# A change to a kernel

A Trainium2 kernel in Tile. Each change is traced through the code before it is run; then its result is given, and at the end why.

## The inputs

From the reference program:

~~~python
kernel_name = 'mk_decoder_postln_d4_seqx_r8_d4c26f'
~~~

The reference program's inputs, by name, type and shape:

~~~text
x: float32 [64, 64, 256]
ctx_2048: float32 [64, 64, 256]
mask_1xSxS2_ff0: float32 [1, 64, 64]
L0_attn_q_w: float32 [256, 256]
L0_attn_q_b: float32 [256]
L0_attn_k_w: float32 [16, 256]
L0_attn_k_b: float32 [16]
L0_attn_v_w: float32 [16, 256]
L0_attn_v_b: float32 [16]
L0_attn_o_w: float32 [256, 256]
L0_attn_o_b: float32 [256]
L0_ffn_wq_gate: int32 [704, 256]
L0_ffn_s_gate: float32 [704]
L0_ffn_wq_up: int32 [704, 256]
L0_ffn_s_up: float32 [704]
L0_ffn_wq_down: int32 [256, 704]
L0_ffn_s_down: float32 [256]
L1_attn_Wq: float32 [256, 2048]
L1_attn_bq: float32 [2048]
L1_attn_Wk: float32 [256, 128]
L1_attn_bk: float32 [128]
L1_attn_Wv: float32 [256, 128]
L1_attn_bv: float32 [128]
L1_attn_Wo: float32 [2048, 256]
L1_attn_bo: float32 [256]
L1_xattn_gamma: float32 []
L1_ffn_W_g: float32 [1024, 256]
L1_ffn_W_u: float32 [1024, 256]
L1_ffn_W_d: float32 [256, 1024]
L2_attn_w_qkv: float32 [768, 256]
L2_attn_w_swiglu: float32 [2048, 256]
L2_attn_w_out: float32 [256, 1024]
L2_xattn_w: float32 [256]
L2_xattn_u: float32 [256]
L2_ffn_weight: bfloat16 [256, 256]
L2_ffn_bias: bfloat16 [256]
L3_attn_Wq: float32 [256, 2048]
L3_attn_Wk: float32 [256, 2048]
L3_attn_Wv: float32 [256, 2048]
L3_attn_Wproj: float32 [2048, 256]
L3_attn_q_rms_w: float32 [128]
L3_attn_k_rms_w: float32 [128]
L3_attn_subln_w: float32 [128]
L3_xattn_Wq: float32 [256, 2048]
L3_xattn_bq: float32 [2048]
L3_xattn_Wk: float32 [256, 512]
L3_xattn_bk: float32 [512]
L3_xattn_Wv: float32 [256, 512]
L3_xattn_bv: float32 [512]
L3_xattn_Wo: float32 [2048, 256]
L3_xattn_qn_w: float32 [128]
L3_xattn_kn_w: float32 [128]
L3_ffn_w_fc: float32 [1024, 256]
L3_ffn_w_proj: float32 [256, 1024]
~~~

## The kernel

This version passes the check below. Parts that the changes do not touch are left out, as marked.

~~~python
import math
from contextlib import ExitStack
import concourse.bass as bass
import concourse.tile as tile
from concourse import bass_isa, mybir
from concourse.masks import make_identity
from concourse._compat import with_exitstack
F32 = mybir.dt.float32
BF16 = mybir.dt.bfloat16
FP8 = mybir.dt.float8e4
I32 = mybir.dt.int32
AF = mybir.ActivationFunctionType
ALU = mybir.AluOpType
AX = mybir.AxisListType
PSUM = bass.MemoryType.PSUM
P = 128
D = 256
S = 64
TG = 4
NTOK = TG * P
NEG = -1.0e30
NEG_INF = -1.0e38
ROUND = 12582912.0
WCOLS = 2048
LAYERS = 12
class Decoder:
    def __init__(self, ctx, tc, ins, out):
        self.ctx, self.tc, self.nc = ctx, tc, tc.nc
        self.ins, self.out = ins, out
        self.n_groups = ins["x"].shape[0] // NTOK
        self.turn = 0
    def pool(self, ctx, name, bufs=2, **kw):
        return ctx.enter_context(self.tc.tile_pool(name=name, bufs=bufs, **kw))
    def copy(self, out, in_):
        self.turn ^= 1
        if self.turn:
            self.nc.scalar.copy(out, in_)
        else:
            self.nc.vector.tensor_copy(out, in_)
    def bank(self, name, tag="mm", bufs=4):
        return self.psum.tile([P, 512], F32, tag=tag, name=name, bufs=bufs)
    def small(self, n, tag, bufs=6):
        return self.smallp.tile([P, n], F32, tag=tag, name=tag, bufs=bufs)
    def rsqrt(self, out, in_, scale, eps):
        nc = self.nc
        nc.vector.tensor_scalar(out, in_, scale, eps, ALU.mult, ALU.add)
        n = out.shape[-1]
        nc.gpsimd.tensor_tensor(out, out, self.neg_half[:, :n], ALU.pow)
    def transpose4(self, in_blocks, name):
        ps = self.bank(name, tag="tr", bufs=2)
        for j, blk in enumerate(in_blocks):
            self.nc.tensor.transpose(ps[:, j * P : (j + 1) * P], blk, self.ident)
        return ps
    def transposed(self, src, pool, tag, bufs=None):
        xt = pool.tile([P, 2, NTOK], F32, tag=tag, name=tag, bufs=bufs)
        for c in range(2):
            ps = self.transpose4([src[:, t, c * P : (c + 1) * P] for t in range(TG)], tag)
            self.copy(xt[:, c, :], ps)
        return xt
    def mean_rstd(self, src, n_tiles, eps):
        nc = self.nc
        n = src.shape[-1]
        parts = (n + 511) // 512
        st = self.smallp.tile([P, n_tiles, 6 * parts], F32, tag="bnst", name="bnst", bufs=4)
        mv = self.smallp.tile([P, n_tiles, 2], F32, tag="bnmv", name="bnmv", bufs=4)
        for t in range(n_tiles):
            for i in range(parts):
                nc.vector.bn_stats(
                    st[:, t, 6 * i : 6 * i + 6], src[:, t, i * 512 : min(n, (i + 1) * 512)]
                )
            nc.vector.bn_aggr(mv[:, t, :], st[:, t, :])
        rstd = self.small(n_tiles, "rstd", bufs=4)
        self.rsqrt(rstd, mv[:, :, 1], 1.0, eps)
        return mv, rstd
    def layernorm(self, out, z, eps=1e-5):
        mv, rstd = self.mean_rstd(z, TG, eps)
        for t in range(TG):
            self.nc.vector.tensor_scalar(
                out[:, t, :], z[:, t, :], mv[:, t, 0:1], rstd[:, t : t + 1], ALU.subtract, ALU.mult
            )
    def softmax_rows(self, p, scores, n, scale, sums):
        nc = self.nc
        nb = self.small(n, "nb", bufs=8)
        nc.vector.tensor_reduce(nb, scores, AX.X, ALU.max, negate=True)
        if scale != 1.0:
            nc.vector.tensor_scalar_mul(nb, nb, scale)
        for i in range(n):
            nc.scalar.activation(
                p[:, i, :],
                scores[:, i, :],
                AF.Exp,
                bias=nb[:, i : i + 1],
                scale=scale,
                accum_out=sums[:, i : i + 1],
            )
    def pipeline(self, items, stages):
        state = {}
        for step in range(len(items) + len(stages) - 1):
            for s in reversed(range(len(stages))):
                i = step - s
                if 0 <= i < len(items):
                    state[i] = stages[s](*items[i], state.get(i))
                    if s == len(stages) - 1:
                        del state[i]
    def weight(self, name, dtype=F32):
        return self.ring.tile([P, WCOLS], dtype, tag="w", name=name)
    def load(self, out, in_):
        self.nc.sync.dma_start(out=out, in_=in_)
    def row(self, name, n, dtype=F32):
        t = self.const.tile([1, n], dtype, tag=name, name=name)
        self.load(t, self.ins[name])
        return t
    def column(self, name, n=1):
        t = self.const.tile([P, n], F32, tag=name, name=name)
        self.load(t, self.ins[name])
        return t
    def spread(self, pool, name, n, dtype=F32):
        t = pool.tile([P, n], dtype, tag=name, name=name)
        self.load(t, self.ins[name].broadcast_to([P, n]))
        return t
    def add_row(self, ps, row, start=False, stop=True):
        self.nc.tensor.matmul(ps, self.ones_row, row, start=start, stop=stop)
    def run(self, layers):
        tc, nc, ctx = self.tc, self.nc, self.ctx
        self.const = self.pool(ctx, "const", 1)
        self.smallp = self.pool(ctx, "small", 4)
        self.xpool = self.pool(ctx, "xpool", 1)
        self.ring = self.pool(ctx, "ring", 8)
        self.psum = self.pool(ctx, "psum", 2, space=PSUM)
        self.X, self.CT = [], []
        for g in range(self.n_groups):
            xg = self.xpool.tile([P, TG, D], F32, tag=f"x{g}", name=f"x{g}")
            self.load(xg, self.ins["x"][g * NTOK : (g + 1) * NTOK, :].rearrange("(t p) d -> p t d", p=P))
            self.X.append(xg)
        self.constants()
        for g in range(self.n_groups):
            ct = self.xpool.tile([P, 2, NTOK], F32, tag=f"ct{g}", name=f"ct{g}")
            self.load(
                ct, self.ins["ctxT"][:, g * NTOK : (g + 1) * NTOK].rearrange("(c p) n -> p c n", p=P)
            )
            self.CT.append(ct)
        steps = [
            self.l0_attn, self.l0_xattn, self.l0_ffn, self.l1_attn, self.l1_xattn, self.l1_ffn,
            self.l2_attn, self.l2_xattn, self.l2_ffn, self.l3_attn, self.l3_xattn, self.l3_ffn,
        ]
        for n in layers:
            with ExitStack() as lctx:
                steps[n](lctx)
        for g in range(self.n_groups):
            nc.sync.dma_start(
                out=self.out[g * NTOK : (g + 1) * NTOK, :].rearrange("(t p) d -> p t d", p=P), in_=self.X[g]
            )
    def constants(self):
        nc, const = self.nc, self.const
        def new(n, name):
            return const.tile([P, n], F32, tag=name, name=name)
        def keep(t, pattern, base, mult, fill):
            nc.gpsimd.affine_select(
                out=t, in_=t, pattern=pattern, compare_op=ALU.is_ge, fill=fill, base=base, channel_multiplier=mult
            )
        self.ident = new(P, "ident")
        make_identity(nc, self.ident)
        self.neg_half = new(32, "neg_half")
        nc.gpsimd.memset(self.neg_half, -0.5)
        self.ones_row = const.tile([1, P], F32, tag="ones_row", name="ones_row")
# ... lines 166 to 188 left out
        for r in range(4):
            rows = self.in8[r * 32 : (r + 1) * 32, :]
            keep(rows, [[-8, 4]], 0, 1, 0.0)
            keep(rows, [[8, 4]], 7, -1, 0.0)
    def l0_attn(self, ctx):
        nc, ins = self.nc, self.ins
# ... lines 195 to 199 left out
        for t, name in ((wq, "l0_qw"), (wk8, "l0_kw"), (wv, "l0_vw"), (wo, "l0_ow")):
            self.load(t, ins[name].rearrange("(c p) n -> p c n", p=P))
        qb, kb = self.column("l0_qb", 2), self.column("l0_kb")
        vb, ob = self.spread(self.const, "l0_vb", 16), self.row("l0_ob", D)
        wk = self.pool(ctx, "l0a", 2)
        groups = {}
        def prepare(g):
            xt = self.transposed(self.X[g], wk, "xt")
            qT = wk.tile([P, 2, NTOK], F32, tag="qT", name="qT")
            for h in range(2):
                ps = self.bank("q")
                for c in range(2):
                    nc.tensor.matmul(ps, wq[:, c, h * P : (h + 1) * P], xt[:, c, :], start=c == 0, stop=c == 1)
                nc.scalar.activation(qT[:, h, :], ps, AF.Identity, bias=qb[:, h : h + 1])
            kT = wk.tile([P, NTOK], F32, tag="kT", name="kT")
            ps = self.bank("k")
            for c in range(2):
                nc.tensor.matmul(ps, wk8[:, c, :], xt[:, c, :], start=c == 0, stop=c == 1)
            nc.scalar.activation(kT, ps, AF.Identity, bias=kb)
            vbd = wk.tile([P, 8, 32], F32, tag="vbd", name="vbd")
            nc.gpsimd.memset(vbd, 0.0)
            ps = self.bank("v")
            psv = ps[:, 0:128].rearrange("p (b d) -> p b d", b=8)
            for b in range(8):
                for r in range(2):
                    for c in range(2):
                        nc.tensor.matmul(
                            psv[r * S : (r + 1) * S, b, :],
                            xt[:, c, b * S : (b + 1) * S],
                            wv[:, c, :],
                            start=c == 0,
                            stop=c == 1,
                        )
            for r in range(2):
                rows = slice(r * S, (r + 1) * S)
                nc.vector.tensor_tensor(
                    vbd[rows, :, 16 * r : 16 * r + 16],
                    psv[rows],
                    vb[rows].unsqueeze(1).broadcast_to([S, 8, 16]),
                    ALU.add,
                )
            z = wk.tile([P, TG, D], F32, tag="z", name="z")
            groups[g] = (qT, kT, vbd, z)
        def scores(g, t, _):
            if t == 0:
                prepare(g)
            qT, kT, _, _ = groups[g]
            s = wk.tile([P, 16, S], F32, tag="s", name="s", bufs=3)
            kbd = []
            for b in (2 * t, 2 * t + 1):
                kk = wk.tile([P, 8, S], F32, tag="kbd", name="kbd", bufs=4)
                nc.gpsimd.tensor_tensor(
                    kk,
                    kT[:, b * S : (b + 1) * S].unsqueeze(1).broadcast_to([P, 8, S]),
                    self.in16.unsqueeze(2).broadcast_to([P, 8, S]),
                    ALU.mult,
                )
                kbd.append(kk)
            for h in range(2):
                ps = self.bank("s")
                for b in range(2):
                    at = t * P + b * S
                    nc.tensor.matmul(
                        ps[b * S : (b + 1) * S, :],
                        qT[:, h, at : at + S],
                        kbd[b].rearrange("p h k -> p (h k)"),
                        start=True,
                        stop=True,
                    )
                nc.vector.tensor_tensor(
                    s[:, 8 * h : 8 * h + 8, :],
                    ps.rearrange("p (h k) -> p h k", h=8),
                    self.causal64.unsqueeze(1).broadcast_to([P, 8, S]),
                    ALU.add,
                )
            mx = self.small(16, "mx16")
            nc.vector.tensor_reduce(mx, s, AX.X, ALU.max)
            nc.vector.tensor_tensor(s, s, mx.unsqueeze(2).broadcast_to([P, 16, S]), ALU.subtract)
            nc.scalar.activation(s, s, AF.Exp, scale=0.25)
            sm = self.small(16, "sm16")
            nc.vector.tensor_reduce(sm, s, AX.X, ALU.add)
            nc.vector.reciprocal(sm, sm)
            nc.gpsimd.tensor_tensor(s, s, sm.unsqueeze(2).broadcast_to([P, 16, S]), ALU.mult)
            return s
        def values(g, t, s):
            vbd = groups[g][2]
            pso = self.bank("ot")
            for h in range(2):
                pairs = [
                    s[:, 8 * h + 2 * j : 8 * h + 2 * j + 2, :].rearrange("p h k -> p (h k)") for j in range(4)
                ]
                ps = self.transpose4(pairs, "pt")
                pt = wk.tile([P, 4, P], F32, tag="pt", name="pt", bufs=3)
                self.copy(pt.rearrange("p j q -> p (j q)"), ps)
                for j in range(4):
                    for b in range(2):
                        nc.tensor.matmul(
                            pso[32 * j : 32 * j + 32, h * P + b * S : h * P + (b + 1) * S],
                            vbd[:, 2 * t + b, :],
                            pt[:, j, b * S : (b + 1) * S],
                            start=True,
                            stop=True,
                        )
            ot = wk.tile([P, 2, P], F32, tag="ot", name="ot", bufs=3)
            self.copy(ot.rearrange("p h q -> p (h q)"), pso[:, : 2 * P])
            return ot
        def output(g, t, ot):
            x, z = self.X[g], groups[g][3]
            ps = self.bank("o", tag="acc", bufs=2)
            for h in range(2):
                nc.tensor.matmul(ps[:, :D], ot[:, h, :], wo[:, h, :], start=h == 0, stop=False)
            self.add_row(ps[:, :D], ob)
            nc.vector.tensor_tensor(z[:, t, :], ps[:, :D], x[:, t, :], ALU.add)
            if t == TG - 1:
                self.layernorm(x, z)
                del groups[g]
        tiles = [(g, t) for g in range(self.n_groups) for t in range(TG)]
        self.pipeline(tiles, [scores, values, output])
    def context(self, pool, g):
        cn = pool.tile([P, TG, D], F32, tag="cn", name="cn")
        self.load(cn, self.ins["ctx"][g * NTOK : (g + 1) * NTOK, :].rearrange("(t p) d -> p t d", p=P))
        return cn
    def l0_xattn(self, ctx):
        nc = self.nc
        wk = self.pool(ctx, "l0x", 2)
        for g in range(self.n_groups):
            x, ct = self.X[g], self.CT[g]
            cn = self.context(wk, g)
            z = wk.tile([P, TG, D], F32, tag="z", name="z")
            for t in range(TG):
                pso = self.bank("o")
                for b in range(2):
# ... lines 332 to 341 left out
                    p = wk.tile([P, 2, D], F32, tag="p", name="p", bufs=3)
# ... lines 343 to 345 left out
                    vt = wk.tile([P, 2, S], F32, tag="vt", name="vt", bufs=3)
# ... lines 347 to 354 left out
    def gated(self, wk, xt, w_gate, w_up, n_hid):
        nc = self.nc
        hs = []
        for h0 in range(0, n_hid, P):
# ... lines 359 to 363 left out
            h = wk.tile([P, NTOK], F32, tag="hid", name="hid", bufs=10)
# ... lines 365 to 368 left out
    def down(self, hs, w_down, t):
        ps = self.bank("down", tag="acc", bufs=2)
        for i, (h, n) in enumerate(hs):
            self.nc.tensor.matmul(
                ps[:, :D], h[:n, t * P : (t + 1) * P], w_down(i, n), start=i == 0, stop=i == len(hs) - 1
            )
        return ps[:, :D]
    def l0_ffn(self, ctx):
        nc, ins = self.nc, self.ins
        wk = self.pool(ctx, "l0f", 2)
        HID = 704
        ws = []
        for name, scale, n, parts in (
            ("l0_wg", "l0_sg", HID, 2),
            ("l0_wu", "l0_su", HID, 2),
            ("l0_wd", "l0_sd", D, 6),
        ):
# ... lines 386 to 403 left out
        for g in range(self.n_groups):
# ... lines 405 to 409 left out
            z = wk.tile([P, TG, D], F32, tag="z", name="z")
# ... lines 411 to 414 left out
    def l1_attn(self, ctx):
        nc, ins = self.nc, self.ins
        DH = 128
        wk = self.pool(ctx, "l1a", 2)
# ... lines 419 to 425 left out
        for i in range(2):
            r = self.weight(f"l1_wo{i}")
            self.load(
                r.rearrange("p (h n) -> p h n", h=8),
                ins["l1_wo"][i * 8 * DH : (i + 1) * 8 * DH, :].rearrange("(h p) n -> p h n", p=P),
            )
            raw.append(r)
        half = wk.tile([P, D], F32, tag="half", name="half", bufs=1)
        nc.vector.tensor_reduce(wo, raw[0].rearrange("p (h n) -> p n h", h=8), AX.X, ALU.add)
        nc.vector.tensor_reduce(half, raw[1].rearrange("p (h n) -> p n h", h=8), AX.X, ALU.add)
        nc.vector.tensor_tensor(wo, wo, half, ALU.add)
        bk, bv = self.column("l1_bk"), self.column("l1_bv_col")
        bv_row, bo = self.row("l1_bv", DH), self.spread(self.const, "l1_bo", D)
        for g in range(self.n_groups):
            x = self.X[g]
            xt = self.transposed(x, wk, "xt")
            kT = wk.tile([P, NTOK], F32, tag="kT", name="kT")
            vT = wk.tile([P, NTOK], F32, tag="vT", name="vT")
            for t_, w_, b_ in ((kT, wkk, bk), (vT, wvv, bv)):
                ps = self.bank("kv")
                for c in range(2):
                    nc.tensor.matmul(ps, w_[:, c, :], xt[:, c, :], start=c == 0, stop=c == 1)
                nc.scalar.activation(t_, ps, AF.Identity, bias=b_)
            v = wk.tile([P, TG, DH], F32, tag="v", name="v")
            ps = self.bank("v")
            for t in range(TG):
                o = ps[:, t * P : (t + 1) * P]
                for c in range(2):
                    nc.tensor.matmul(o, xt[:, c, t * P : (t + 1) * P], wvv[:, c, :], start=c == 0, stop=False)
                self.add_row(o, bv_row)
            self.copy(v.rearrange("p t d -> p (t d)"), ps)
            ps = self.bank("s")
            for t in range(TG):
                cols = slice(t * P, (t + 1) * P)
                nc.tensor.matmul(ps[:, cols], vT[:, cols], kT[:, cols], start=True, stop=True)
            s = wk.tile([P, TG, P], F32, tag="s", name="s")
            nc.vector.tensor_tensor(
                s,
                ps.rearrange("p (t i) -> p t i", t=TG),
                self.same.unsqueeze(1).broadcast_to([P, TG, P]),
                ALU.add,
            )
            sm = self.small(TG, "sm4")
            self.softmax_rows(s, s, TG, 1.0 / DH, sm)
            nc.vector.reciprocal(sm, sm)
            pt = wk.tile([P, TG, P], F32, tag="pt", name="pt")
            self.copy(pt.rearrange("p t j -> p (t j)"), self.transpose4([s[:, t, :] for t in range(TG)], "pt"))
            ps = self.bank("ot")
            for t in range(TG):
                nc.tensor.matmul(ps[:, t * P : (t + 1) * P], v[:, t, :], pt[:, t, :], start=True, stop=True)
            ot = wk.tile([P, NTOK], F32, tag="ot", name="ot")
            self.copy(ot, ps)
            xb = wk.tile([P, TG, D], F32, tag="xb", name="xb")
            nc.gpsimd.tensor_tensor(xb, x, bo.unsqueeze(1).broadcast_to([P, TG, D]), ALU.add)
            z = wk.tile([P, TG, D], F32, tag="z", name="z")
            for t in range(TG):
                ps = self.bank("o", tag="acc", bufs=2)
                nc.tensor.matmul(ps[:, :D], ot[:, t * P : (t + 1) * P], wo, start=True, stop=True)
                nc.vector.scalar_tensor_tensor(
                    z[:, t, :], ps[:, :D], sm[:, t : t + 1], xb[:, t, :], ALU.mult, ALU.add
                )
            self.layernorm(x, z)
    def l1_xattn(self, ctx):
        nc = self.nc
        wk = self.pool(ctx, "l1x", 2)
        gamma = self.spread(self.const, "l1_gamma", 1)
        scale = 1.0 / math.sqrt(8.0)
        groups, tiles = {}, {}
        def prepare(g, t):
            cn, ct = groups[g][0], self.CT[g]
            ke = wk.tile([P, 4, D], F32, tag="ke", name="ke")
            nc.gpsimd.tensor_tensor(
                ke,
                cn[:, t, :].unsqueeze(1).broadcast_to([P, 4, D]),
                self.in8.unsqueeze(2).broadcast_to([P, 4, D]),
                ALU.mult,
            )
            ve = wk.tile([P, 2, 4, 4, 32], F32, tag="ve", name="ve")
            nc.gpsimd.memset(ve, 0.0)
            for lc in range(2):
                src = ct[:, lc, t * P : (t + 1) * P].rearrange("p (r c) -> p r c", r=4)
                for j in range(4):
                    nc.gpsimd.tensor_copy(ve[:, lc, :, j, 8 * j : 8 * j + 8], src[:, :, 8 * j : 8 * j + 8])
            return ke, ve, self.bank("ret", tag="acc", bufs=2)
        def scores(g, t, r, qc, pr, _):
            if (r, qc, pr) == (0, 0, 0):
                if t == 0:
                    groups[g] = (self.context(wk, g), wk.tile([P, TG, D], F32, tag="z", name="z"))
                tiles[g, t] = prepare(g, t)
            ke = tiles[g, t][0]
            rows = slice(32 * r, 32 * r + 32)
            ps = self.bank("s")
            nc.tensor.matmul(
                ps,
                self.X[g][rows, t, qc * P : (qc + 1) * P],
                ke[rows, 2 * pr : 2 * pr + 2, :].rearrange("p j l -> p (j l)"),
                start=True,
                stop=True,
            )
            p = wk.tile([P, 2, D], F32, tag="p", name="p", bufs=4)
            sm = self.small(2, "sm2")
            self.softmax_rows(p, ps.rearrange("p (j l) -> p j l", j=2), 2, scale, sm)
            nc.vector.reciprocal(sm, sm)
            nc.gpsimd.tensor_tensor(p, p, sm.unsqueeze(2).broadcast_to([P, 2, D]), ALU.mult)
            return p
        def turned(g, t, r, qc, pr, p):
            ps = self.transpose4([p[:, i, lc * P : (lc + 1) * P] for i in range(2) for lc in range(2)], "pt")
            pt = wk.tile([P, 4, P], F32, tag="pt", name="pt", bufs=4)
            self.copy(pt.rearrange("p j q -> p (j q)"), ps)
            return pt
        def values(g, t, r, qc, pr, pt):
            _, ve, ret = tiles[g, t]
            for i in range(2):
                for lc in range(2):
                    nc.tensor.matmul(
                        ret[32 * r : 32 * r + 32, qc * P : (qc + 1) * P],
                        ve[:, lc, r, 2 * pr + i, :],
                        pt[:, 2 * i + lc, :],
                        start=(pr, i, lc) == (0, 0, 0),
                        stop=(pr, i, lc) == (1, 1, 1),
                    )
            if (r, qc, pr) != (3, 1, 1):
                return
            x, z = self.X[g], groups[g][1]
            nc.vector.scalar_tensor_tensor(z[:, t, :], ret[:, :D], gamma[:, 0:1], x[:, t, :], ALU.mult, ALU.add)
            del tiles[g, t]
            if t == TG - 1:
                self.layernorm(x, z)
                del groups[g]
        units = [
            (g, t, r, qc, pr)
            for g in range(self.n_groups)
            for t in range(TG)
            for r in range(4)
            for qc in range(2)
            for pr in range(2)
        ]
        self.pipeline(units, [scores, turned, values])
    def quantized_rows(self, out, src, n_tiles, n, eps, work, levels):
        nc = self.nc
        mv, rstd = self.mean_rstd(src, n_tiles, eps)
        for t in range(n_tiles):
            nc.vector.tensor_scalar(
                work[:, t, :], src[:, t, :], mv[:, t, 0:1], rstd[:, t : t + 1], ALU.subtract, ALU.mult
            )
        am, s = self.small(n_tiles, "am"), self.small(n_tiles, "qs")
        nc.vector.tensor_reduce(am, work, AX.X, ALU.max, apply_absolute_value=True)
        nc.vector.reciprocal(s, am)
        nc.vector.tensor_scalar_mul(s, s, float(levels))
        nc.vector.tensor_scalar_mul(am, am, 1.0 / levels)
        for t in range(n_tiles):
            w, st, rt = work[:, t, :], s[:, t : t + 1], am[:, t : t + 1]
            if levels == 127:
                nc.vector.tensor_scalar(w, w, st, ROUND, ALU.mult, ALU.add)
                nc.vector.tensor_scalar(w, w, -ROUND, -128.0, ALU.add, ALU.max)
                nc.vector.tensor_scalar(out[:, t, :], w, 127.0, rt, ALU.min, ALU.mult)
            else:
                nc.vector.tensor_scalar(w, w, st, 128.0, ALU.mult, ALU.min)
                nc.vector.tensor_scalar(out[:, t, :], w, -128.0, rt, ALU.max, ALU.mult)
    def l1_ffn(self, ctx):
        nc, ins = self.nc, self.ins
        wk = self.pool(ctx, "l1f", 2)
        ws = []
        for name in ("l1_wg", "l1_wu", "l1_wd"):
            w = self.weight(name)
            n = ins[name].shape[1]
            self.load(w.rearrange("p (c n) -> p c n", n=n), ins[name].rearrange("(c p) n -> p c n", p=P))
            below = wk.tile([P, WCOLS], F32, tag="below", name="below", bufs=1)
            nc.gpsimd.tensor_scalar(below, w, 0.0, None, ALU.is_lt)
            nc.vector.scalar_tensor_tensor(w, w, 0.0, below, ALU.is_gt, ALU.subtract)
            ws.append(w.rearrange("p (c n) -> p c n", n=n))
        wg, wu, wd = ws
        for g in range(self.n_groups):
            x = self.X[g]
            xq = wk.tile([P, TG, D], F32, tag="xq", name="xq")
            self.quantized_rows(xq, x, TG, D, 1e-8, xq, 127)
            xt = self.transposed(xq, wk, "xt")
            hs = self.gated(
                wk, xt, lambda c, h, n: wg[:, c, h : h + n], lambda c, h, n: wu[:, c, h : h + n], 1024
            )
            z = wk.tile([P, TG, D], F32, tag="z", name="z")
            for t in range(TG):
                ps = self.down(hs, lambda i, n: wd[:, i, :], t)
                nc.vector.tensor_tensor(z[:, t, :], ps, x[:, t, :], ALU.add)
            self.layernorm(x, z)
    def l2_attn(self, ctx):
        nc, ins = self.nc, self.ins
        EPS = 1.1920929e-07
        wk = self.pool(ctx, "l2a", 2)
        wqkv = self.weight("l2_wqkv")[:, : 2 * 768].rearrange("p (c n) -> p c n", c=2)
        self.load(wqkv, ins["l2_wqkv"].rearrange("(c p) n -> p c n", p=P))
        wsg = []
        for c in range(2):
            w = self.weight(f"l2_wsg{c}")
            self.load(w, ins["l2_wsg"][c * P : (c + 1) * P, :])
            wsg.append(w)
        wout = self.weight("l2_wout").rearrange("p (c n) -> p c n", n=D)
        self.load(wout, ins["l2_wout"].rearrange("(c p) n -> p c n", p=P))
        for g in range(self.n_groups):
            x = self.X[g]
            sq = wk.tile([P, TG, D], F32, tag="sq", name="sq", bufs=1)
# ... lines 627 to 630 left out
            xr = wk.tile([P, TG, D], F32, tag="xr", name="xr", bufs=1)
# ... lines 632 to 634 left out
            y = wk.tile([P, TG, D], F32, tag="y", name="y", bufs=1)
            for t in range(TG):
# ... lines 637 to 644 left out
                sq2 = wk.tile([P, 2, D], F32, tag="sq2", name="sq2")
# ... lines 646 to 651 left out
                eq = wk.tile([P, D], F32, tag="eq", name="eq")
                nc.scalar.activation(eq, pqk[:, :D], AF.Exp, scale=s2[:, 0:1])
                wv = wk.tile([P, 2, D], F32, tag="wv", name="wv")
# ... lines 655 to 666 left out
            z = wk.tile([P, TG, D], F32, tag="z", name="z")
# ... lines 668 to 671 left out
    def l2_xattn(self, ctx):
        nc = self.nc
        wk = self.pool(ctx, "l2x", 2)
        w, u = self.column("l2_w", 2), self.column("l2_u", 2)
        NB = NTOK // S
        decay = wk.tile([P, 2, NB, S], F32, tag="decay", name="decay", bufs=1)
# ... lines 678 to 680 left out
        for g in range(self.n_groups):
            x, v = self.X[g], self.CT[g]
            k = self.transposed(x, wk, "xt")
            y = wk.tile([P, 2, NTOK], F32, tag="y", name="y", bufs=1)
            for c in range(2):
                kc, vc = k[:, c, :], v[:, c, :]
                o = wk.tile([P, NB, S], F32, tag="o", name="o")
# ... lines 688 to 691 left out
                op = wk.tile([P, NB, S], F32, tag="op", name="op")
# ... lines 693 to 695 left out
                uk = wk.tile([P, NTOK], F32, tag="uk", name="uk")
                nc.vector.tensor_scalar_add(uk, kc, u[:, c : c + 1])
                no = wk.tile([P, NTOK], F32, tag="no", name="no")
                nc.vector.tensor_tensor(no, opf, uk, ALU.max)
                e = wk.tile([P, 4, NTOK], F32, tag="e", name="e")
# ... lines 701 to 707 left out
                ev = wk.tile([P, 2, NTOK], F32, tag="ev", name="ev")
# ... lines 709 to 711 left out
                for i, add in enumerate((ev[:, 0, :], e[:, 3, :])):
                    pq = wk.tile([P, NTOK + 1], F32, tag=f"pq{i}", name=f"pq{i}")
# ... lines 714 to 722 left out
            z = wk.tile([P, TG, D], F32, tag="z", name="z", bufs=1)
# ... lines 724 to 727 left out
    def all_max(self, col):
        nc = self.nc
        m = self.small(1, "allmax", bufs=2)
        nc.gpsimd.partition_all_reduce(m, col, P, bass_isa.ReduceOp.max)
        nc.vector.tensor_scalar_max(m, m, 1e-6)
        r = self.small(1, "allmaxr", bufs=2)
        nc.vector.reciprocal(r, m)
        return m, r
    def l2_ffn(self, ctx):
        nc, ins = self.nc, self.ins
        wk = self.pool(ctx, "l2f", 2)
        w = wk.tile([P, 2, D], BF16, tag="w", name="w", bufs=1)
# ... lines 740 to 742 left out
        nc.vector.tensor_reduce(col, w, AX.XY, ALU.max, apply_absolute_value=True)
        ws, rws = self.all_max(col)
        wq = wk.tile([P, 2, D], FP8, tag="wq", name="wq", bufs=1)
        nc.vector.tensor_scalar(wq, w, rws, None, ALU.mult, saturate=False)
# ... lines 747 to 754 left out
        for g in range(self.n_groups):
            x = self.X[g]
            xq = wk.tile([P, 2, NTOK], FP8, tag="xq", name="xq")
# ... lines 758 to 760 left out
            z = wk.tile([P, TG, D], F32, tag="z", name="z")
            for t in range(TG):
# ... lines 763 to 767 left out
                y = wk.tile([P, D], BF16, tag="y", name="y")
# ... lines 769 to 772 left out
    def head_rms(self, wk, ps, out, eps, tag):
        nc = self.nc
        p3 = ps.rearrange("p (h d) -> p h d", h=4)
        sq = wk.tile([P, 4, P], F32, tag="sq", name="sq")
        nc.scalar.activation(sq, p3, AF.Square)
        r = self.small(4, "hr" + tag)
        nc.vector.tensor_reduce(r, sq, AX.X, ALU.add)
        self.rsqrt(r, r, 1.0 / P, eps)
        nc.vector.tensor_tensor(out, p3, r.unsqueeze(2).broadcast_to([P, 4, P]), ALU.mult)
    def heads_transposed(self, wk, src, tag, scale=None, bufs=2):
        ps = self.transpose4([src[:, h, :] for h in range(4)], tag)
        out = wk.tile([P, 4, P], F32, tag=tag, name=tag, bufs=bufs)
        flat = out.rearrange("p h t -> p (h t)")
        if scale is None:
            self.copy(flat, ps)
        else:
            nc = self.nc
            nc.scalar.activation(flat, ps, AF.Copy, scale=scale)
        return out
    def project(self, ps, lhs, w, cols, bias=None):
        for c in range(2):
            self.nc.tensor.matmul(ps, lhs(c), w(c, cols), start=c == 0, stop=c == 1 and bias is None)
        if bias is not None:
            self.add_row(ps, bias)
    def head_probs(self, wk, qT, kT, bias, kv_shared):
        nc = self.nc
        ps = self.bank("s")
# ... lines 800 to 802 left out
        s = wk.tile([P, 4, P], F32, tag="s", name="s")
# ... lines 804 to 806 left out
        sm = self.small(4, "smh")
# ... lines 808 to 810 left out
    def head_values(self, wk, s, sm, v, kv_shared):
        nc = self.nc
        pt = self.heads_transposed(wk, s, "pt")
        ps = self.bank("pv")
        for h in range(4):
            vv = v if kv_shared else v[:, h, :]
            nc.tensor.matmul(ps[:, h * P : (h + 1) * P], pt[:, h, :], vv, start=True, stop=True)
        y = wk.tile([P, 4, P], F32, tag="y", name="y")
        nc.vector.tensor_tensor(
            y, ps.rearrange("p (h d) -> p h d", h=4), sm.unsqueeze(2).broadcast_to([P, 4, P]), ALU.mult
        )
        return y
    def head_output(self, acc, yt, w, hb):
        for h in range(4):
            n = 4 * hb + h
            self.nc.tensor.matmul(
                acc[:, :D], yt[:, h, :], w[n // 8][:, (n % 8) * D : (n % 8 + 1) * D], start=n == 0, stop=n == 15
            )
    def head_units(self):
        return [(g, t, hb) for g in range(self.n_groups) for t in range(TG) for hb in range(4)]
# ... lines 831 to 843 left out
    def l3_attn(self, ctx):
        nc = self.nc
        EPS = 1e-5
        wk = self.pool(ctx, "l3a", 2)
# ... lines 848 to 852 left out
        dist = wk.tile([P, P], F32, tag="dist", name="dist", bufs=1)
# ... lines 854 to 857 left out
        bias = wk.tile([P, 16, P], F32, tag="bias", name="bias", bufs=1)
# ... lines 859 to 863 left out
        groups, tiles = {}, {}
        def heads(g, t, hb, _):
            if hb == 0:
                if t == 0:
                    groups[g] = (
                        self.transposed(self.X[g], wk, "xt"),
                        wk.tile([P, TG, D], F32, tag="z", name="z", bufs=1),
                    )
                tiles[g, t] = self.bank("acc", tag="acc", bufs=2)
# ... lines 873 to 876 left out
            for w, tag in ((wq, "q"), (wkk, "k")):
                ps = self.bank(tag)
                self.project(ps, xs, lambda c, n: w[c][:, n], cols)
                n = wk.tile([P, 4, P], F32, tag="n" + tag, name="n" + tag)
                self.head_rms(wk, ps, n, EPS, tag)
                normed.append(n)
            v = wk.tile([P, 4, P], F32, tag="v", name="v", bufs=3)
# ... lines 884 to 886 left out
            return normed, v
        def probs(g, t, hb, state):
            (nq, nk), v = state
            qT = self.heads_transposed(wk, nq, "qT", qw, bufs=1)
            kT = self.heads_transposed(wk, nk, "kT", kw, bufs=1)
            return *self.head_probs(wk, qT, kT, bias[:, 4 * hb : 4 * hb + 4, :], False), v
        def values(g, t, hb, state):
            s, sm, v = state
            y = self.head_values(wk, s, sm, v, False)
            sq = wk.tile([P, 4, P], F32, tag="sq", name="sq")
            nc.scalar.activation(sq, y, AF.Square)
            r = self.small(4, "hry")
            nc.vector.tensor_reduce(r, sq, AX.X, ALU.add)
            self.rsqrt(r, r, 1.0 / P, EPS)
            nc.gpsimd.tensor_tensor(y, y, r.unsqueeze(2).broadcast_to([P, 4, P]), ALU.mult)
            return y
        def output(g, t, hb, y):
            acc = tiles[g, t]
            self.head_output(acc, self.heads_transposed(wk, y, "yT"), wp, hb)
            if hb == 3:
                x, z = self.X[g], groups[g][1]
                nc.vector.tensor_tensor(z[:, t, :], acc[:, :D], x[:, t, :], ALU.add)
                if t == TG - 1:
                    self.layernorm(x, z)
        self.pipeline(self.head_units(), [heads, probs, values, output])
    def l3_xattn(self, ctx):
        nc, ins = self.nc, self.ins
        EPS = 1e-6
        wk = self.pool(ctx, "l3x", 2)
# ... lines 916 to 920 left out
        bq, bk, bv = (
            wk.tile([1, n], F32, tag=name, name=name, bufs=1)
# ... lines 923 to 927 left out
        mask = wk.tile([P, P], F32, tag="mask", name="mask", bufs=1)
# ... lines 929 to 931 left out
        groups, tiles = {}, {}
        def keys_values(g, t):
            ct = self.CT[g]
            cs = lambda c: ct[:, c, t * P : (t + 1) * P]
            ps = self.bank("k")
            self.project(ps, cs, lambda c, n: kv[:, 0, c, n], slice(0, 512), bk)
            n = wk.tile([P, 4, P], F32, tag="nk", name="nk")
            self.head_rms(wk, ps, n, EPS, "k")
            v = wk.tile([P, 4, P], F32, tag="v", name="v")
            ps = self.bank("v")
            self.project(ps, cs, lambda c, n: kv[:, 1, c, n], slice(0, 512), bv)
            self.copy(v.rearrange("p h d -> p (h d)"), ps)
            return n, v
        def queries(g, t, hb, _):
            if hb == 0:
                if t == 0:
                    groups[g] = (
                        self.transposed(self.X[g], wk, "xt"),
                        wk.tile([P, TG, D], F32, tag="z", name="z"),
                    )
                tiles[g, t] = [self.bank("acc", tag="acc", bufs=2), *keys_values(g, t)]
# ... lines 953 to 956 left out
            n = wk.tile([P, 4, P], F32, tag="nq", name="nq")
            self.head_rms(wk, ps, n, EPS, "q")
            return n
        def probs(g, t, hb, nq):
            if hb == 0:
                tiles[g, t][1] = self.heads_transposed(wk, tiles[g, t][1], "kT", kw)
            kT = tiles[g, t][1]
            qT = self.heads_transposed(wk, nq, "qT", qw)
            return self.head_probs(wk, qT, kT[:, hb, :], mask.unsqueeze(1).broadcast_to([P, 4, P]), True)
        def values(g, t, hb, state):
            s, sm = state
            return self.head_values(wk, s, sm, tiles[g, t][2][:, hb, :], True)
        def output(g, t, hb, y):
            acc = tiles[g, t][0]
            self.head_output(acc, self.heads_transposed(wk, y, "yT"), wo, hb)
            if hb == 3:
                x, z = self.X[g], groups[g][1]
                nc.vector.tensor_tensor(z[:, t, :], acc[:, :D], x[:, t, :], ALU.add)
                if t == TG - 1:
                    self.layernorm(x, z)
        self.pipeline(self.head_units(), [queries, probs, values, output])
    def ternary(self, wk, name):
        nc, ins = self.nc, self.ins
# ... lines 980 to 983 left out
        nc.vector.tensor_reduce(col, w, AX.X, ALU.add, apply_absolute_value=True)
# ... lines 985 to 989 left out
        below = wk.tile([P, WCOLS], F32, tag="below", name="below", bufs=1)
# ... lines 991 to 993 left out
    def l3_ffn(self, ctx):
        nc = self.nc
        EPS = 1e-6
        HID = 1024
        wk = self.pool(ctx, "l3f", 2)
        wfc, gfc = self.ternary(wk, "l3f_wfc")
        wpr, gpr = self.ternary(wk, "l3f_wproj")
        for g in range(self.n_groups):
            x = self.X[g]
            xq = wk.tile([P, TG, D], F32, tag="xq", name="xq")
            self.quantized_rows(xq, x, TG, D, EPS, xq, 128)
            xt = self.transposed(xq, wk, "xt")
            z = wk.tile([P, TG, D], F32, tag="z", name="z")
            for t in range(TG):
                h = wk.tile([P, 1, HID], F32, tag="h", name="h", bufs=3)
# ... lines 1009 to 1017 left out
                ht = wk.tile([P, 8, P], F32, tag="ht", name="ht")
# ... lines 1019 to 1027 left out
def decoder_kernel(ctx: ExitStack, tc: tile.TileContext, ins, out, layers):
    Decoder(ctx, tc, ins, out).run(layers)
def _laid_out(i):
# ... lines 1031 to 1033 left out
    T = np.transpose
# ... lines 1035 to 1091 left out
def kernel(**inputs):
# ... lines 1093 to 1096 left out
    shape = inputs["x"].shape
    nc = bacc.Bacc("TRN2", target_bir_lowering=False, num_devices=1)
    arrays, ins = {}, {}
    for name, a in _laid_out(inputs).items():
        a = np.ascontiguousarray(a)
        arrays[f"in_{name}"] = a
        ins[name] = nc.dram_tensor(f"in_{name}", a.shape, mybir.dt.from_np(a.dtype), kind="ExternalInput").ap()
    out = nc.dram_tensor("out_0", (shape[0] * shape[1], D), F32, kind="ExternalOutput").ap()
# ... lines 1105 to 1109 left out
~~~

## The check

Each version is built for the chip and then run in the instruction-level simulator with its race detector on. The run must end, and the outputs must be finite and agree with the reference within bounds. A version can fail by a data race, a semaphore race, a deadlock, NaN or inf, wrong values, a read of memory that it has not written, or a refusal by the build. The simulator fills memory that was never written with NaN and refuses most reads of bytes that still belong to an earlier tile. Tile gives a tile its slot at its first write; tiles of one tag take their slots in the order in which the code first writes them, while other ready work may be reordered; a deadlock over slots is found when the kernel is built.

## Change 1, to the kernel above

~~~diff
--- before.py
+++ after.py
@@ -486,81 +486,150 @@
                 )
             self.layernorm(x, z)
     def l1_xattn(self, ctx):
-        nc = self.nc
+        nc, ins = self.nc, self.ins
         wk = self.pool(ctx, "l1x", 2)
         gamma = self.spread(self.const, "l1_gamma", 1)
         scale = 1.0 / math.sqrt(8.0)
-        groups, tiles = {}, {}
-        def prepare(g, t):
-            cn, ct = groups[g][0], self.CT[g]
-            ke = wk.tile([P, 4, D], F32, tag="ke", name="ke")
-            nc.gpsimd.tensor_tensor(
-                ke,
-                cn[:, t, :].unsqueeze(1).broadcast_to([P, 4, D]),
-                self.in8.unsqueeze(2).broadcast_to([P, 4, D]),
-                ALU.mult,
-            )
-            ve = wk.tile([P, 2, 4, 4, 32], F32, tag="ve", name="ve")
-            nc.gpsimd.memset(ve, 0.0)
+        K, NB = 9, 4
+        xr = [wk.tile([P, 4, D], F32, tag=f"xr{i}", name="xr", bufs=1) for i in range(NB)]
+        cr = [wk.tile([P, 4, D], F32, tag=f"cr{i}", name="cr", bufs=1) for i in range(NB)]
+        vt = [wk.tile([P, 2, 16, 32], F32, tag=f"vt{i}", name="vt", bufs=1) for i in range(2)]
+        mc = [wk.tile([P, 4, 32], F32, tag=f"mc{i}", name="mc", bufs=1) for i in range(2)]
+        for t in cr:
+            nc.gpsimd.memset(t, 1.0)
+        for t in vt:
+            nc.gpsimd.memset(t, 0.0)
+            nc.gpsimd.memset(t[:, :, :, 8:9], 1.0)
+        for t in mc:
+            nc.vector.memset(t, 0.0)
+        dram = lambda name, shape: [
+            self.tc.dram_tile(shape, F32, name=f"l1x_{name}{g}") for g in range(self.n_groups)
+        ]
+        xd, rd, sd, qd = (dram(n, [NTOK, D]) for n in "xrsq")
+        md = [self.tc.dram_tile([P, P], F32, name=f"l1x_m{i}") for i in range(NB)]
+        state = {}
+        def load(g, t):
+            i = (g * TG + t) % NB
+            if t == 0:
+                nc.sync.dma_start(out=xd[g].rearrange("(t p) d -> p t d", p=P), in_=self.X[g])
+            for r in range(4):
+                rows = slice(t * P + 32 * r, t * P + 32 * r + 32)
+                part = slice(32 * r, 32 * r + 8)
+                self.load(
+                    cr[i][part],
+                    ins["ctx"][g * NTOK + rows.start : g * NTOK + rows.stop, :].rearrange("(j d) c -> d j c", d=8),
+                )
+                self.load(xr[i][part], xd[g][rows, :].rearrange("(j d) c -> d j c", d=8))
+        def largest(g, t, j, rp):
+            i = (g * TG + t) % NB
+            m = mc[i % 2]
+            ps = self.psum.tile([P, 2, 2, D], F32, tag="sq", name="sq", bufs=2)
+            for qc in range(2):
+                for k in range(2):
+                    rows = slice(32 * (2 * rp + k), 32 * (2 * rp + k) + 8)
+                    nc.tensor.matmul(
+                        ps[:, k, qc, :], xr[i][rows, j, qc * P : (qc + 1) * P], cr[i][rows, j, :],
+                        start=True, stop=True,
+                    )
+            nc.vector.tensor_reduce(
+                m[:, 2 * rp : 2 * rp + 2, 2 * j : 2 * j + 2], ps, AX.X, ALU.max, negate=True
+            )
+        def move(g, t):
+            i = (g * TG + t) % NB
+            ps = self.psum.tile([P, 512], F32, tag="ret", name="mt", bufs=2)
+            nc.tensor.transpose(ps[:, :P], mc[i % 2].rearrange("p r n -> p (r n)"), self.ident)
+            mt = wk.tile([P, P], F32, tag="mt", name="mt")
+            nc.vector.tensor_copy(mt, ps[:, :P])
+            nc.sync.dma_start(out=md[i], in_=mt)
+            self.load(
+                xr[i][8:P:32].rearrange("r j q -> r (j q)"),
+                md[i].rearrange("(r n) q -> r (n q)", r=4)[:, : 8 * P],
+            )
+        def values(g, t):
+            v = vt[t % 2]
+            src = self.CT[g][:, :, t * P : (t + 1) * P].rearrange("p c (h d) -> p c h d", d=8)
+            for c in range(2):
+                nc.gpsimd.tensor_copy(v[:, c, :, :8], src[:, c])
+            state[g, t] = wk.tile([P, 4, D], F32, tag="r", name="r", bufs=2)
+        def weighted(g, t, j, rp):
+            i = (g * TG + t) % NB
+            sts = []
+            for k in range(2):
+                sts.append(self.psum.tile([P, 2, D], F32, tag="sk", name="sk", bufs=2))
             for lc in range(2):
-                src = ct[:, lc, t * P : (t + 1) * P].rearrange("p (r c) -> p r c", r=4)
-                for j in range(4):
-                    nc.gpsimd.tensor_copy(ve[:, lc, :, j, 8 * j : 8 * j + 8], src[:, :, 8 * j : 8 * j + 8])
-            return ke, ve, self.bank("ret", tag="acc", bufs=2)
-        def scores(g, t, r, qc, pr, _):
-            if (r, qc, pr) == (0, 0, 0):
-                if t == 0:
-                    groups[g] = (self.context(wk, g), wk.tile([P, TG, D], F32, tag="z", name="z"))
-                tiles[g, t] = prepare(g, t)
-            ke = tiles[g, t][0]
-            rows = slice(32 * r, 32 * r + 32)
-            ps = self.bank("s")
-            nc.tensor.matmul(
-                ps,
-                self.X[g][rows, t, qc * P : (qc + 1) * P],
-                ke[rows, 2 * pr : 2 * pr + 2, :].rearrange("p j l -> p (j l)"),
-                start=True,
-                stop=True,
-            )
-            p = wk.tile([P, 2, D], F32, tag="p", name="p", bufs=4)
-            sm = self.small(2, "sm2")
-            self.softmax_rows(p, ps.rearrange("p (j l) -> p j l", j=2), 2, scale, sm)
+                for k in range(2):
+                    r = (2 * rp + 2 + k) % 4
+                    rows = slice(32 * r, 32 * r + K)
+                    nc.tensor.matmul(
+                        sts[k][:, lc, :], cr[i][rows, j, lc * P : (lc + 1) * P], xr[i][rows, j, :],
+                        start=True, stop=True,
+                    )
+            if j % 2 == 0 and rp == 0:
+                state["ret"] = self.psum.tile([P, 2, D], F32, tag="ret", name="ret", bufs=2)
+            ret = state["ret"]
+            es = []
+            for k in range(2):
+                e = wk.tile([P, 2, D], F32, tag="e", name="e", bufs=5)
+                nc.scalar.activation(e, sts[k], AF.Exp, scale=scale)
+                es.append(e)
+            for lc in range(2):
+                for k in range(2):
+                    r = (2 * rp + 2 + k) % 4
+                    nc.tensor.matmul(
+                        ret[32 * r : 32 * r + 32, j % 2, :], vt[t % 2][:, lc, 4 * r + j, :], es[k][:, lc, :],
+                        start=lc == 0, stop=lc == 1,
+                    )
+            if j % 2 == 1 and rp == 1:
+                out = state[g, t][:, j - 1 : j + 1, :]
+                nc.scalar.copy(out, ret)
+        def store(g, t):
+            r_ = state.pop((g, t))
+            for r in range(4):
+                nc.sync.dma_start(
+                    out=rd[g][t * P + 32 * r : t * P + 32 * r + 32, :].rearrange("(j d) c -> d j c", d=8),
+                    in_=r_[32 * r : 32 * r + 8],
+                )
+            nc.sync.dma_start(
+                out=sd[g][16 * t : 16 * t + 16, :].rearrange("(r j) c -> r j c", r=4), in_=r_[8:P:32]
+            )
+        def finish(g):
+            NH = 16 * TG
+            sm = wk.tile([NH, D], F32, tag="sm", name="sm", bufs=1)
+            self.load(sm, sd[g][:NH, :])
             nc.vector.reciprocal(sm, sm)
-            nc.gpsimd.tensor_tensor(p, p, sm.unsqueeze(2).broadcast_to([P, 2, D]), ALU.mult)
-            return p
-        def turned(g, t, r, qc, pr, p):
-            ps = self.transpose4([p[:, i, lc * P : (lc + 1) * P] for i in range(2) for lc in range(2)], "pt")
-            pt = wk.tile([P, 4, P], F32, tag="pt", name="pt", bufs=4)
-            self.copy(pt.rearrange("p j q -> p (j q)"), ps)
-            return pt
-        def values(g, t, r, qc, pr, pt):
-            _, ve, ret = tiles[g, t]
-            for i in range(2):
-                for lc in range(2):
-                    nc.tensor.matmul(
-                        ret[32 * r : 32 * r + 32, qc * P : (qc + 1) * P],
-                        ve[:, lc, r, 2 * pr + i, :],
-                        pt[:, 2 * i + lc, :],
-                        start=(pr, i, lc) == (0, 0, 0),
-                        stop=(pr, i, lc) == (1, 1, 1),
-                    )
-            if (r, qc, pr) != (3, 1, 1):
-                return
-            x, z = self.X[g], groups[g][1]
-            nc.vector.scalar_tensor_tensor(z[:, t, :], ret[:, :D], gamma[:, 0:1], x[:, t, :], ALU.mult, ALU.add)
-            del tiles[g, t]
-            if t == TG - 1:
-                self.layernorm(x, z)
-                del groups[g]
-        units = [
-            (g, t, r, qc, pr)
-            for g in range(self.n_groups)
-            for t in range(TG)
-            for r in range(4)
-            for qc in range(2)
-            for pr in range(2)
-        ]
-        self.pipeline(units, [scores, turned, values])
+            nc.vector.tensor_scalar(sm, sm, gamma[:NH, 0:1], None, ALU.mult)
+            nc.sync.dma_start(
+                out=qd[g].rearrange("(h d) c -> h d c", d=8), in_=sm.unsqueeze(1).broadcast_to([NH, 8, D])
+            )
+            rows = lambda a: a.rearrange("(t p) c -> p t c", p=P)
+            z = wk.tile([P, TG, D], F32, tag="z", name="z", bufs=1)
+            q = wk.tile([P, TG, D], F32, tag="q", name="q", bufs=1)
+            self.load(z, rows(rd[g]))
+            self.load(q, rows(qd[g]))
+            nc.gpsimd.tensor_tensor(z, z, q, ALU.mult)
+            nc.gpsimd.tensor_tensor(z, z, self.X[g], ALU.add)
+            self.layernorm(self.X[g], z)
+        tiles = [(g, t) for g in range(self.n_groups) for t in range(TG)]
+        n = len(tiles)
+        load(*tiles[0])
+        load(*tiles[1])
+        for step in range(n + 2):
+            if step + 2 < n:
+                load(*tiles[step + 2])
+            if step >= 2:
+                values(*tiles[step - 2])
+            for j in range(4):
+                for rp in range(2):
+                    if step < n:
+                        largest(*tiles[step], j, rp)
+                    if step >= 2:
+                        weighted(*tiles[step - 2], j, rp)
+            if step < n:
+                move(*tiles[step])
+            if step >= 2:
+                store(*tiles[step - 2])
+                if tiles[step - 2][1] == TG - 1:
+                    finish(tiles[step - 2][0])
     def quantized_rows(self, out, src, n_tiles, n, eps, work, levels):
         nc = self.nc
         mv, rstd = self.mean_rstd(src, n_tiles, eps)
~~~

### Trace

1. The diff is one hunk that rewrites `l1_xattn`.
- Setup: SBUF tags `xr0..3`, `cr0..3` [P,4,256], `vt0..1` [P,2,16,32], `mc0..1` [P,4,32], memsets; DRAM tiles `xd`, `rd`, `sd`, `qd` per group, `md` four times.
- `load`: stores `self.X[g]` to `xd[g]`, loads 8 partitions per quadrant into `cr[i]`, `xr[i]`.
- `largest`: new PSUM tag `sq`, [P,2,2,D] fp32, bufs=2; reduce into `mc`.
- `move`: new PSUM tag `ret`, [P,512], bufs=2; `mt`, `md[i]`, write to `xr[i][8:P:32]`.
- `values`: copies into `vt`; tag `r`.
- `weighted`: new PSUM tag `sk`, [P,2,D], bufs=2; tag `ret` again; tag `e`, bufs=5.
- `store`, `finish`: `rd`, `sd`, `qd`; tags `sm`, `z`, `q`.
- Removed: `prepare`, `scores`, `turned`, the old `values`, `self.pipeline`. They used PSUM tags `mm`, `tr`, `acc`. They held no hand-written waits.
- A new driver loop of `n + 2` steps.

2. Which pool takes the new PSUM tags? All three come from `self.psum.tile(...)`. `run` creates that pool once, `self.psum = self.pool(ctx, "psum", 2, space=PSUM)`, on the outer `ctx`, not on a layer's `lctx`. It stays open over all twelve steps, and the diff opens no PSUM pool of its own.

3. Banks held already. The Trainium skill, page "PSUM — Partial Sum Buffer", gives 8 banks of 2 KiB per partition, 16 KiB in all.
- `bank(self, name, tag="mm", bufs=4)`: [P,512] fp32 is 2048 bytes, 4 banks.
- `transpose4`: `tag="tr", bufs=2`, 2 banks.
- `tag="acc", bufs=2`: 2 banks.

The sum is 8 banks, 16384 bytes, the whole memory. `l0_attn`, `l1_attn`, `down` and the layer 3 functions are unchanged and still use all three tags. Removing the old `l1_xattn` frees none of them.

4. Banks added.
- `sq`: 2·2·256·4 = 4096 bytes, 2 banks, times 2 bufs: 4 banks.
- `sk`: 2·256·4 = 2048 bytes, times 2: 2 banks.
- `ret`: both shapes are 2048 bytes, times 2: 2 banks.

That is another 16384 bytes. The new layer alone would fit exactly in 8 banks. Do the new tags share slots with the old ones? Slots are shared among tiles of the same tag, and `sq`, `sk`, `ret` match none of `mm`, `tr`, `acc`. The old code's `self.bank("ret", tag="acc", bufs=2)` had `ret` only as a name. One pool now carries six tags and asks 32768 bytes per partition against 16384. The call that sets `layers` is left out of `kernel`; agreement with the reference needs all layers. The build has no PSUM space for this pool.

5. The remaining places, taken as if space were found. Bank conflicts between row tiles: the Trainium skill, same page, states that two TensorE writes from different row tiles of one tiling mode into one bank and quadrant at the same time collide. In `largest`, rp=0: k=0 uses rows 0..7 and writes `ps[:, 0, qc, :]`, bytes 0..2047; k=1 uses rows 32..39 and writes bytes 2048..4095. Each row tile has its own bank. In `weighted`, `sts[0]` and `sts[1]` are separate tiles, and both `lc` of one k use the same rows. This closes.

6. Accumulation in `ret`. For rp=0, r = 2, 3; for rp=1, r = 0, 1. The order is lc=0 start on quadrant 2, start on quadrant 3, then lc=1 on each. A start clears bits only on the quadrants written, so the interleaved groups are independent. For j=1, the start clears quadrant bits after the j=0 group has finished, and the data stays. `nc.scalar.copy(out, ret)` at j odd, rp=1 reads 128 partitions and both halves, all written, since `vt[...][:, lc, 4*r+j, :]` has 32 columns. Columns 9..31 are the zero memset.

7. Slots of `ret`. At step 2 the first writes run: ret(j=0,1), ret(j=2,3), then `mt` in `move`. The third waits for the first's release, which is the scalar copy at j=1, earlier in program order. For `sk`, two tiles per call fill both slots, and each is released by its Exp. `sq` is released by its reduce. No cycle forms.

8. First reads.
- `cr[i]` partition 32r+8: `nc.gpsimd.memset(t, 1.0)`; `load` writes only `32*r : 32*r+8`, so the ones persist.
- `xr[i]` partition 32r+8: written by `move(step)`, read with K=9 by `weighted` at step+2. `largest` reads only 8 rows.
- `mc`: the whole tile is transposed; columns 8..31 come from `nc.vector.memset(t, 0.0)`.
- `sd[g][:NH]`: `store` writes rows 16t..16t+15, t=0..3, rows 0..63 = NH.
- `rd[g]`, `qd[g]`: all 512 rows written before the loads.

Every read has a writer under the same name.

9. Rotation with NB=4. Step 0 loads tile 2 into slot 2, step 1 tile 3 into slot 3. Step 2: `load(*tiles[4])` writes `cr[0]`, `xr[0]` rows 32r..32r+7. In the same step, later in program order, `weighted(*tiles[0], j, rp)` reads `cr[0]`, `xr[0]`. Does tile 0 still find its data? (step+2) mod 4 equals (step−2) mod 4, and the load is written first, so the dependency tracking orders the read after the new load. `weighted` for tile 0 then multiplies tile 4's keys and queries with tile 0's negated maximum and tile 0's values. This happens whenever n > 4, for tiles 0..n−5; the last four tiles (steps n−2 to n+1, no load) are right. The number of groups is 64·64 tokens of `x` over NTOK = 512, that is 8. With two or more groups the values are wrong; an overflow would need a scaled excess near 88.

10. Indices. `m[:, r, 2*j+qc]` holds the negated maximum of query qc·128+p. After the transpose, row 32r+2j+qc of `md`; `[:, : 8 * P]` flattens n=0..7 by q into (j, qc, q), matching `"r j q -> r (j q)"`. `cr` row d, slice j is token 32r+8j+d; `src[:, c]` head h=4r+j covers tokens 8h..8h+7, the same. `sd` row 16t+4r+j expands to rows 8h+d of `qd`, aligned with `rd`. These agree.

11. Operands. GpSimd instructions touch only SBUF, and every DMA moves SBUF or DRAM. The DMAs on `xr[i][8:P:32]` and `r_[8:P:32]` step partitions in dim 0; the Trainium skill, page "DMA: Bandwidth & Descriptors", says partitions come from dim 0 and does not say whether a step of 32 builds. That stays open and could only be a further refusal. `xd[g]` is stored from `self.X[g]` before `finish(g)` overwrites it, and no other group's `finish` touches it.

12. Ranking. The PSUM overflow of step 4, 16 banks asked of 8 in a pool that lives through the whole kernel, is met at build time on any schedule. The slot overwrite of step 9 would give wrong values only in a run, which comes later. The forecast is a refusal by the build for lack of PSUM space.

Verdict before the run: the build refuses it (chance of passing: 3 in 100).

### Result

The version was refused by the build.

~~~text
ValueError: Not enough space for pool "psum" with 32 kb per partition, max_allocated=0 in MemoryType.PSUM. There was 8 banks left
  Pool allocated at kernel.py:33
  line 1175, in kernel: decoder_kernel(tc, ins, out, range(LAYERS))
~~~

## Trying a fix

Steps 3 and 4 found it: pool "psum" asks the message's 32 kb, 16 banks, with 8 left. Reusing `mm`, `tr` and `acc` adds none; the 4096-byte `sq` must become two one-bank tiles. Step 9's overwrite is mended too: the load follows `weighted`.

~~~diff
--- before.py
+++ after.py
@@ -524,18 +524,21 @@
             i = (g * TG + t) % NB
             m = mc[i % 2]
-            ps = self.psum.tile([P, 2, 2, D], F32, tag="sq", name="sq", bufs=2)
+            pss = []
+            for k in range(2):
+                pss.append(self.psum.tile([P, 2, D], F32, tag="mm", name="sq", bufs=4))
             for qc in range(2):
                 for k in range(2):
                     rows = slice(32 * (2 * rp + k), 32 * (2 * rp + k) + 8)
                     nc.tensor.matmul(
-                        ps[:, k, qc, :], xr[i][rows, j, qc * P : (qc + 1) * P], cr[i][rows, j, :],
+                        pss[k][:, qc, :], xr[i][rows, j, qc * P : (qc + 1) * P], cr[i][rows, j, :],
                         start=True, stop=True,
                     )
-            nc.vector.tensor_reduce(
-                m[:, 2 * rp : 2 * rp + 2, 2 * j : 2 * j + 2], ps, AX.X, ALU.max, negate=True
-            )
+            for k in range(2):
+                nc.vector.tensor_reduce(
+                    m[:, 2 * rp + k, 2 * j : 2 * j + 2], pss[k], AX.X, ALU.max, negate=True
+                )
         def move(g, t):
             i = (g * TG + t) % NB
-            ps = self.psum.tile([P, 512], F32, tag="ret", name="mt", bufs=2)
+            ps = self.bank("mt", tag="acc", bufs=2)
             nc.tensor.transpose(ps[:, :P], mc[i % 2].rearrange("p r n -> p (r n)"), self.ident)
             mt = wk.tile([P, P], F32, tag="mt", name="mt")
@@ -556,5 +559,5 @@
             sts = []
             for k in range(2):
-                sts.append(self.psum.tile([P, 2, D], F32, tag="sk", name="sk", bufs=2))
+                sts.append(self.psum.tile([P, 2, D], F32, tag="tr", name="sk", bufs=2))
             for lc in range(2):
                 for k in range(2):
@@ -566,5 +569,5 @@
                     )
             if j % 2 == 0 and rp == 0:
-                state["ret"] = self.psum.tile([P, 2, D], F32, tag="ret", name="ret", bufs=2)
+                state["ret"] = self.psum.tile([P, 2, D], F32, tag="acc", name="ret", bufs=2)
             ret = state["ret"]
             es = []
@@ -615,6 +618,4 @@
         load(*tiles[1])
         for step in range(n + 2):
-            if step + 2 < n:
-                load(*tiles[step + 2])
             if step >= 2:
                 values(*tiles[step - 2])
@@ -625,4 +626,6 @@
                     if step >= 2:
                         weighted(*tiles[step - 2], j, rp)
+            if step + 2 < n:
+                load(*tiles[step + 2])
             if step < n:
                 move(*tiles[step])
~~~

The pool keeps 4 `mm`, 2 `tr` and 2 `acc` banks: 16384 bytes. Each `sq` tile is written by one row tile, so no bank mixes two. Each `load` now waits for the last `weighted` of its slot, and its tile is first used two steps later. The risks left are the SBUF total, about 69 KiB for this layer beside ring and constants, the DMAs that step partitions by 32, and the DRAM tiles; none looks likely to fail. Chance of passing: 77 in 100.

The patched version passed the check.

The run confirms the patched version, in the simulator and not on a chip; neither mend was tested alone. It cures the PSUM fault. It gives up one reduce over both row groups, now two, and loads issued ahead of `weighted`. "must become two" is too strong: a pool per step could keep `sq`. "Each `load` now waits" is false for tiles 0 to 3, whose slots have no earlier `weighted`, and "first used two steps later" is false for tiles 0 and 1, which are loaded before the loop and used at steps 0 and 1.

## Why change 1 failed

The rule is the size of PSUM cited in step 3: a partition has 8 banks of 2 KiB. Before the change the three old tags filled them exactly, and `l1_xattn` drew on those same tags through `bank` and `transpose4`, which is what let it build.

The second fault, found by reading and not shown by a run of its own, falls under another rule: a slot whose index is kept by hand may be refilled only after its last reader in program order, since the tracking keeps conflicting accesses in whatever order the code writes them. The old `l1_xattn` took a fresh tile for each use, with no slot index kept by hand.

On a chip. The build refuses this version, so no program exists and nothing reaches a chip.

The trace in hindsight. Steps 3 and 4 decided it. Step 4 took all layers for granted with `kernel` left out; the message prints `range(LAYERS)`. Step 7 is wrong that the first writes of tag `ret` run at step 2: `move` already writes an `mt` tile of that tag at steps 0 and 1. Each is released by its copy to SBUF, so the finding that no cycle forms is unchanged. The overwrite in step 9 was not run; the patched version does not have it, since `load(*tiles[step + 2])` moves behind `weighted`. The doubt in step 11 is settled for the build: the patched version keeps `xr[i][8:P:32]` and `r_[8:P:32]`, and they build and pass in the simulator.

To carry over. When a change brings new PSUM tags, find where the pool is opened and how long it stays open, then take for each tag its largest tile, rounded up to whole banks, times `bufs`, and add this over every tag of that pool and of any other PSUM pool open at the same time, those of untouched layers included, against 8 banks of 2 KiB.
